# A change to a kernel

A Trainium2 kernel in Tile for eight cores. Each change is traced through the code before it is run; then its result is given, and at the end why.

## The inputs

From the reference program:

~~~python
kernel_name = 'mk_seq_postln_d1_jaxref_r4_cfb98f'
_drawn_inputs = setup_float32
def setup_float32(seed: int=0):
    np.random.seed(seed)
    _w = jnp.asarray
    def _L0_attn_setup():
        import jax, jax.numpy as jnp
        import numpy as np
        B, T, C = (8, 512, 256)
        key = jax.random.key(0)
        ks = jax.random.split(key, 5)
        s_in = 1.0 / np.sqrt(C)
        s3 = 1.0 / np.sqrt(3 * C)
        return {'x': jax.random.normal(ks[0], (B, T, C), dtype=jnp.float32), 'w_attn': jax.random.normal(ks[1], (C, 3 * C), dtype=jnp.float32) * s_in, 'b_attn': jnp.zeros((3 * C,), dtype=jnp.float32), 'w_proj': jax.random.normal(ks[2], (C, C), dtype=jnp.float32) * s_in, 'b_proj': jnp.zeros((C,), dtype=jnp.float32)}
    _L0_attn_in = _L0_attn_setup()
    def _L0_ffn_setup():
        import jax, jax.numpy as jnp
        import numpy as np
        CAPACITY_RATIO = 0.75
        key = jax.random.key(0)
        k1, k2, k3 = jax.random.split(key, 3)
        B, L, D = (4, 2048, 256)
        x = jax.random.normal(k1, (B, L, D), dtype=jnp.float32)
        w_router = jax.random.normal(k2, (D,), dtype=jnp.float32) * 0.02
        w_block = jax.random.normal(k3, (D, D), dtype=jnp.float32) * 0.02
        return {'x': x, 'w_router': w_router, 'w_block': w_block}
    _L0_ffn_in = _L0_ffn_setup()
    _d = {'L0_attn_x': _L0_attn_in['x'], 'L0_attn_w_attn': _L0_attn_in['w_attn'], 'L0_attn_b_attn': _L0_attn_in['b_attn'], 'L0_attn_w_proj': _L0_attn_in['w_proj'], 'L0_attn_b_proj': _L0_attn_in['b_proj'], 'L0_ffn_w_router': _L0_ffn_in['w_router'], 'L0_ffn_w_block': _L0_ffn_in['w_block']}
    _x0 = _d['L0_attn_x']
    _d['L0_attn_x'] = jax.random.normal(jax.random.fold_in(jax.random.key(0), 1), (2, 4096, 256), dtype=_x0.dtype)
    del _x0
    return _d
def setup_float32(seed=0):
    import zlib
    import numpy as np
    out = dict(_drawn_inputs(seed))
    spreads = {'L0_attn_b_attn': (0.0, 0.1), 'L0_attn_b_proj': (0.0, 0.1)}
    factors = {}
    for name, (base, spread) in spreads.items():
        noise = np.random.default_rng([zlib.crc32(name.encode()), seed]).standard_normal(out[name].shape)
        drawn = base * np.exp(spread * noise) if base else spread * noise
        out[name] = jnp.asarray(drawn.astype(out[name].dtype))
    for name, factor in factors.items():
        out[name] = (out[name] * factor).astype(out[name].dtype)
    return out
def setup_inputs():
    return {k: jnp.asarray(v).astype(jnp.bfloat16) for k, v in setup_float32(0).items()}
~~~

## The kernel

This version passes the check below. Lines that stand in the diff are not repeated here, as marked.

~~~python
from concourse import mybir, bass
import concourse.tile as tile
from concourse.libnrt import PhysicalAddress, logical_to_physical_core_id
from concourse.kernels.custom_comms.operand import get_peer_info
F32 = mybir.dt.float32
BF = mybir.dt.bfloat16
I32 = mybir.dt.int32
A = mybir.AluOpType
AF = mybir.ActivationFunctionType
ET = mybir.EngineType
AX = mybir.AxisListType
GROUPS = [list(range(8))]
KSEL = 3072
EPS = 1e-5
VW = 260
GC = 0.044715
GK = 0.7978845608028654
SAFE = 55.0
def input_shard_spec():
    return {}
def _phys(arm, r):
    p = logical_to_physical_core_id(arm.logical - arm.logical % 8 + r, arm.node_id_4, trn_type="TRN2")
    return PhysicalAddress.from_phys(p, node_id=arm.node_id_4) if isinstance(p, int) else p
def kernel(tc, ins, outs):
    nc = tc.nc
    x = ins["L0_attn_x"]
    out = outs[0]
    w_attn, b_attn = ins["L0_attn_w_attn"], ins["L0_attn_b_attn"]
    w_proj, b_proj = ins["L0_attn_w_proj"], ins["L0_attn_b_proj"]
# ... lines 30 to 36 stand in the diff
            tc.psum_pool(name="psM", bufs=1) as psM, \
            tc.manual_schedule():
        pid = nc.sync.partition_id()
        wqk_in = cp.tile([128, 2, 512], BF, name="wqk_in")
        wv_in = cp.tile([128, 2, 256], BF, name="wv_in")
        wp = cp.tile([128, 2, 256], BF, name="wp")
        wblk = cp.tile([128, 2, 256], BF, name="wblk")
        bq = cp.tile([128, 2], BF, name="bq")
        bv = cp.tile([128, 2], BF, name="bv")
        bp = cp.tile([1, 256], BF, name="bp")
        wr = cp.tile([1, 256], BF, name="wr")
        xc = [cp.tile([128, 4, 256], BF, name=f"xc{b}") for b in range(2)]
        xo = [cp.tile([128, 4, 256], BF, name=f"xo{b}") for b in range(2)]
        wa3 = w_attn.rearrange("(h p) n -> p h n", p=128)
        xc_view = [x[b].rearrange("(g r p) c -> r p g c", g=4, r=8, p=128) for b in range(2)]
        xo_view = [x[b].rearrange("(g p r) c -> r p g c", g=4, p=128, r=8) for b in range(2)]
        def ld(t, view):
            nc.sync.dma_start(out=t[:], in_=view[bass.ds(pid, 1)].rearrange("r p g c -> p (r g) c"))
        S.dma_start(out=wqk_in[:], in_=wa3[:, :, 0:512])
        ld(xc[0], xc_view[0])
        ld(xo[0], xo_view[0])
        S.dma_start(out=wv_in[:], in_=wa3[:, :, 512:768])
        nc.sync.dma_start(out=wp[:], in_=w_proj.rearrange("(h p) n -> p h n", p=128))
        ld(xc[1], xc_view[1])
        S.dma_start(out=bq[:], in_=b_attn[0:256].rearrange("(h p) -> p h", p=128))
        ld(xo[1], xo_view[1])
        nc.sync.dma_start(out=bv[:], in_=b_attn[512:768].rearrange("(h p) -> p h", p=128))
        nc.sync.dma_start(out=bp[:], in_=b_proj.rearrange("(o n) -> o n", o=1))
        nc.sync.dma_start(out=wr[:], in_=w_r.rearrange("(o n) -> o n", o=1))
        nc.sync.dma_start(out=wblk[:], in_=w_b.rearrange("(h p) n -> p h n", p=128))
        onesb = cp.tile([128, 128], BF, name="onesb")
        V.memset(onesb[:], 1.0)
        ident = cp.tile([128, 128], BF, name="ident")
        G.affine_select(ident[:], onesb[:], [[-1, 128]], A.is_equal, 0.0, base=0, channel_multiplier=1)
        ones32 = cp.tile([128, 128], F32, name="ones32")
        V.memset(ones32[:], 1.0)
        halfb = cp.tile([128, 1], BF, name="halfb")
        V.memset(halfb[:], 0.5)
        pidv = V.partition_id()
        rtab = cp.tile([128, 8], F32, name="rtab")
        G.iota(rtab[:], [[1, 8]], base=0, channel_multiplier=0, allow_small_or_imprecise_dtypes=True)
        rcol = cp.tile([128, 1], F32, name="rcol")
        V.tensor_copy(rcol[:], rtab[:, bass.ds(pidv, 1)])
        ident32 = cp.tile([128, 128], F32, name="ident32")
        G.affine_select(ident32[:], ones32[:], [[-1, 128]], A.is_equal, 0.0, base=0, channel_multiplier=1)
# ... lines 82 to 90 stand in the diff
        GT = [cp.tile([128, 2, 512], BF, name=f"GT{b}") for b in range(2)]
# ... lines 92 to 310 stand in the diff
        ffn_done = [0, 0]
        for b in range(2):
            G.memset(cnt[b][:], 0.0)
        npb = [0]
        def emit_S(grp):
            b, g, kind, gp = grp
            ps = psS.tile([128, 8, 128], F32, name="s")
            q0 = g * 128
# ... lines 319 to 346 stand in the diff
            if kind == "A":
                if part == 1:
# ... lines 349 to 367 stand in the diff
            V.scalar_tensor_tensor(h_[:], av[:, 0:256], rD[:, 0:1], xb[b][:, g, :], A.mult, A.add)
# ... lines 369 to 386 stand in the diff
            G.tensor_scalar(r2[:], rp[:, 0:1], 2.0, None, A.mult)
            yield
            x1b = wk.tile([128, 256], BF, name="x1b")
            S.activation(x1b[:], h_[:], AF.Identity, bias=nb[:, 0:1], scale=rp[:, 0:1])
            dg = wk.tile([128, 128], F32, name="dg")
            V.tensor_scalar(dg[:], ident32[:], sc[b][e][:, ei:ei + 1], None, A.mult)
            G.tensor_scalar(yu[b][g][:], h_[:], rp[:, 1:2], nb[:, 1:2], A.mult, A.add)
            yield
            pr = psM.tile([128, 128], F32, name="m")
            T.matmul(pr[:], ones32[:], dg[:], start=True, stop=True)
            S.copy(row[b][:, g * 128:(g + 1) * 128], pr[:])
            yield
            pt = psM.tile([128, 2, 128], BF, name="m")
            for h in range(2):
                T.transpose(pt[:, h, :], x1b[:, h * 128:(h + 1) * 128], ident[:])
            x1T = wk.tile([128, 2, 128], BF, name="x1T")
            V.tensor_copy(x1T[:], pt[:])
            yield
            u = psM.tile([128, 256], F32, name="u")
            for h in range(2):
                T.matmul(u[:], x1T[:, h, :], wblk[:, h, :], start=h == 0, stop=h == 1)
            sq = wk.tile([128, 256], F32, name="sq")
            S.activation(sq[:], u[:], AF.Square)
            V.scalar_tensor_tensor(sq[:], sq[:], 1.0 / GC, u[:], A.add, A.mult)
            yield
            th = sq
            S.activation(th[:], sq[:], AF.Tanh, scale=GK * GC)
            yield
            V.scalar_tensor_tensor(th[:], th[:], 1.0, u[:], A.add, A.mult)
            z = wk.tile([128, 256], F32, name="z")
            V.scalar_tensor_tensor(z[:], h_[:], r2[:, 0:1], th[:], A.mult, A.add)
            bs2 = wk.tile([128, 6], F32, name="bs2")
            mv2 = wk.tile([128, 2], F32, name="mv2")
            V.bn_stats(bs2[:], z[:])
            V.bn_aggr(mv2[:], bs2[:])
            rz = wk.tile([128, 1], F32, name="rz")
            nz = wk.tile([128, 1], F32, name="nz")
            G.tensor_scalar(rz[:], mv2[:, 1:2], 4.0 * EPS, None, A.add)
            G.tensor_tensor(rz[:], rz[:], mhalf[:, 0:1], A.pow)
            G.tensor_scalar(nz[:], rz[:], mv2[:, 0:1], -1.0, A.mult, A.mult)
            yield
            ys = z
# ... lines 429 to 486 stand in the diff
                cc.wait_inc(cc.sems[0], inc, acquire=[sx[b][e][:]])
# ... lines 488 to 496 stand in the diff
        def finish(b):
            for n in range(4):
                V.tensor_scalar(sel[b][:, n:n + 1], cnt[b][:, n:n + 1], KSEL - 0.25 - nhalf[b][n], None, A.is_lt)
            ov = out[b].rearrange("(g p r) c -> g p r c", g=4, p=128)
            with tc.collective(replica_groups=GROUPS, shared_outs=[t[:] for t in rb[b]], sems=4, stream=f"send{b}") as cc:
                for g in range(4):
                    V.scalar_tensor_tensor(rb[b][g][:, 0, :], dz[b][g][:], sel[b][:, g:g + 1], yu[b][g][:], A.mult, A.add)
                for arm in tc.SwitchCoreId([ET.Pool, ET.SP]):
                    me = arm.logical % 8
                    root = _phys(arm, 0)
                    if me:
                        p = get_peer_info(arm.pa, root)
                        for g in range(4):
                            cc.remote_dma(rb[b][g][:, me], rb[b][g][:, 0], remote_sem=cc.sems[g], pid=p.peer_pid,
                                          routing_id=p.peer_routing_id, dma_engine_mask=p.peer_dma_mask)
                    else:
                        n = sum(bin(get_peer_info(_phys(arm, r), root).peer_dma_mask).count("1") for r in range(1, 8))
                        cc.wait_entry_barrier(synchronizes=[t[:] for t in rb[b]])
                        for g in range(4):
                            cc.wait_inc(cc.sems[g], n, acquire=[rb[b][g][:]])
                            nc.sync.dma_start(out=ov[g], in_=rb[b][g][:])
            yield
        def advance():
            for gen in list(gens):
                try:
                    next(gen)
                except StopIteration:
                    gens.remove(gen)
        groups = []
        for b in range(2):
            for g in range(4):
                groups += [(b, g, "A", g), (b, g, "B", g)] + [(b, g, "F", gp) for gp in range(g)]
        pend = None
        def run_AV(pend, last):
            pg, pP = pend
            emit_AV(pg, pP, 0, last)
            if pg[2] == "F":
                advance()
            emit_AV(pg, pP, 1, last)
# ... lines 536 to 546 stand in the diff
            advance()
~~~

## The check

Each version is built for the chip and then run in the instruction-level simulator with its race detector on. The run must end, and the outputs must be finite and agree with the reference within bounds. A version can fail by a data race, a semaphore race, a deadlock, NaN or inf, wrong values, a read of memory that it has not written, or a refusal by the build. The simulator fills memory that was never written with NaN and refuses most reads of bytes that still belong to an earlier tile. Tile gives a tile its slot at its first write; tiles of one tag take their slots in the order in which the code first writes them, while other ready work may be reordered; a deadlock over slots is found when the kernel is built.

## Change 1, to the kernel above

~~~diff
--- before.py
+++ after.py
@@ -30,7 +30,7 @@
     w_r, w_b = ins["L0_ffn_w_router"], ins["L0_ffn_w_block"]
     V, S, G, T = nc.vector, nc.scalar, nc.gpsimd, nc.tensor
     with tc.sbuf_pool(name="const", bufs=1) as cp, \
-            tc.sbuf_pool(name="pp", bufs=3) as pp, \
+            tc.sbuf_pool(name="pp", bufs=3) as pp, tc.sbuf_pool(name="cmp", bufs=4) as cmp_, \
             tc.sbuf_pool(name="wk", bufs=2) as wk, tc.sbuf_pool(name="w1", bufs=1) as w1, \
             tc.psum_pool(name="psS", bufs=2) as psS, \
             tc.psum_pool(name="psA", bufs=2) as psA, \
@@ -82,9 +82,15 @@
         mhalf = cp.tile([128, 2], F32, name="mhalf")
         V.memset(mhalf[:], -0.5)
         PB = [cp.tile([128, 4, 128], BF, name=f"PB{i}") for i in range(2)]
-        xTx = [[cp.tile([128, 8, 256], BF, name=f"xTx{b}{g}") for g in range(4)] for b in range(2)]
-        Vx = [[cp.tile([128, 8, VW], BF, name=f"Vx{b}{g}") for g in range(4)] for b in range(2)]
-        nmall = cp.tile([128, 8, 2], F32, name="nmall")
+        mio = w1.tile([128, 4, 64], F32, name="big2")
+        G.iota(mio[:], [[-128, 4], [8, 64]], base=0, channel_multiplier=-1, allow_small_or_imprecise_dtypes=True)
+        riota = cp.tile([128, 128], F32, name="riota")
+        G.iota(riota[:], [[1, 128]], base=0, channel_multiplier=-8, allow_small_or_imprecise_dtypes=True)
+        gtab = cp.tile([128, 4], F32, name="gtab")
+        G.iota(gtab[:], [[1024, 4]], base=0, channel_multiplier=0, allow_small_or_imprecise_dtypes=True)
+        XT = [cp.tile([128, 4, 8, 256], BF, name=f"XT{b}") for b in range(2)]
+        VX = [cp.tile([128, 4, 8, VW], BF, name=f"VX{b}") for b in range(2)]
+        nmall = [cp.tile([128, 8, 1], F32, name=f"nmall{b}") for b in range(2)]
         vo = [cp.tile([128, 4, VW], BF, name=f"vo{b}") for b in range(2)]
         xcT = [cp.tile([128, 4, 2, 128], BF, name=f"xcT{b}") for b in range(2)]
         xoT = [cp.tile([128, 2, 512], BF, name=f"xoT{b}") for b in range(2)]
@@ -92,219 +98,252 @@
         xb = [cp.tile([128, 4, 256], F32, name=f"xb{b}") for b in range(2)]
         xn2 = cp.tile([128, 2, 4], F32, name="xn2")
         nm = cp.tile([128, 2], F32, name="nm")
-        ALL = [t[:] for b in range(2) for t in xTx[b] + Vx[b]] + [nmall[:]]
-        with tc.collective(replica_groups=GROUPS, shared_outs=ALL, sems=17) as cc:
-            sem_of = {}
-            incs = []
-            def bcast(k, dst, src):
-                inc = cc.remote_dma_broadcast_einops(dst[:], src, remote_sem=cc.sems[k], repeat="R p f -> S p R f")
-                incs.append((k, inc, dst))
+        def xT(b, g, j, h):
+            return XT[b][:, g, j, h * 128:(h + 1) * 128]
+        slots = {"m": psM, "u": psM, "s": psS, "av": psA}
+        def pt_(tag, shape, dt):
+            return slots[tag].tile(shape, dt, name=tag)
+        def evac(eng, o, i):
+            V.tensor_copy(o, i) if eng == "v" else S.copy(o, i)
+        def transp_c(b, gp, tag, eng):
+            ps = pt_(tag, [128, 2, 2, 128], BF)
+            for k in range(2):
+                for h in range(2):
+                    T.transpose(ps[:, k, h, :], xc[b][:, 2 * gp + k, h * 128:(h + 1) * 128], ident[:])
+            evac(eng, xcT[b][:, 2 * gp:2 * gp + 2], ps[:])
+        def transp_o(b, h, tag, eng):
+            ps = pt_(tag, [128, 512], BF)
+            for g in range(4):
+                T.transpose(ps[:, g * 128:(g + 1) * 128], xo[b][:, g, h * 128:(h + 1) * 128], ident[:])
+            evac(eng, xoT[b][:, h, :], ps[:])
+        def make_G(b, ch, tag, eng):
+            ps = pt_(tag, [128, 512], F32)
+            for h in range(2):
+                T.matmul(ps[:], wqk[:, h, ch * 128:(ch + 1) * 128], xoT[b][:, h, :], start=h == 0, stop=h == 1)
+            if eng == "v":
+                V.tensor_scalar(GT[b][:, ch, :], ps[:], gb[:, ch:ch + 1], None, A.add)
+            else:
+                S.activation(GT[b][:, ch, :], ps[:], AF.Identity, bias=gb[:, ch:ch + 1])
+        def make_V(b, g, tag, eng):
+            ps = pt_(tag, [128, 256], F32)
+            for h in range(2):
+                T.matmul(ps[:], xcT[b][:, g, h, :], wvp[:, h, :], start=h == 0, stop=h == 1)
+            evac(eng, vo[b][:, g, 0:256], ps[:])
+        def norms(b, engs):
+            for g in range(4):
+                if engs[g] == "v":
+                    junk = wk.tile([128, 256], BF, name="junk")
+                    V.scalar_tensor_tensor(junk[:], xc[b][:, g, :], 1.0, xc[b][:, g, :], A.mult, A.mult, accum_out=xn2[:, b, g:g + 1])
+                else:
+                    junk = wk.tile([128, 256], F32, name="sq")
+                    S.activation(junk[:], xc[b][:, g, :], AF.Square, accum_out=xn2[:, b, g:g + 1])
+            V.tensor_reduce(nm[:, b:b + 1], xn2[:, b, :], axis=AX.X, op=A.max)
+        def bcast(cc, k, dst, src):
+            inc = cc.remote_dma_broadcast_einops(dst, src, remote_sem=cc.sems[k], repeat="R p f -> S p R f")
+            return (k, inc, dst)
+        def send_xT(cc, k, b, g):
+            return bcast(cc, k, XT[b][:, g], xcT[b][:, g, :, :].rearrange("p h n -> p (h n)"))
+        def send_V(cc, k, b, g):
+            return bcast(cc, k, VX[b][:, g], vo[b][:, g, :])
+        def transpose_w(src, col0, tag, eng, name):
+            t = pp.tile([128, 2, 256], BF, name="P")
+            ps = pt_(tag, [128, 2, 256], BF)
+            for dh in range(2):
+                for ch in range(2):
+                    T.transpose(ps[:, dh, ch * 128:(ch + 1) * 128], src[:, ch, col0 + dh * 128: col0 + dh * 128 + 128], ident[:])
+            evac(eng, t[:], ps[:])
+            return t
+        def wprod(o, lT, r_, ch, tag, eng):
+            ps = pt_(tag, [128, 256], F32)
+            for dh in range(2):
+                T.matmul(ps[:], lT[:, dh, ch * 128:(ch + 1) * 128], r_[:, dh, :], start=dh == 0, stop=dh == 1)
+            evac(eng, o[:, ch, :], ps[:])
+        ALL = [XT[0][:], VX[0][:], XT[1][:, 0], VX[1][:, 0], nmall[0][:], nmall[1][:]]
+        mask = cp.tile([128, 4, 64], BF, name="mask")
+        with tc.collective(replica_groups=GROUPS, shared_outs=ALL, sems=9) as cc:
             warm = psM.tile([128, 512], F32, name="m")
-            for _ in range(14):
+            for _ in range(26):
                 T.matmul(warm[:, 0:128], onesb[:], onesb[:], start=True, stop=True)
             V.memset(vo[0][:, :, 256:VW], 1.0)
             V.memset(vo[1][:, :, 256:VW], 1.0)
-            def transp_c(b):
-                ps = psS.tile([128, 4, 2, 128], BF, name="s")
-                for g in range(4):
-                    for h in range(2):
-                        T.transpose(ps[:, g, h, :], xc[b][:, g, h * 128:(h + 1) * 128], ident[:])
-                V.tensor_copy(xcT[b][:, 0:2], ps[:, 0:2])
-                S.copy(xcT[b][:, 2:4], ps[:, 2:4])
-            def send_xT(b, g):
-                bcast(8 * b + g, xTx[b][g], xcT[b][:, g, :, :].rearrange("p h n -> p (h n)"))
-            def send_V(b, g):
-                bcast(8 * b + 4 + g, Vx[b][g], vo[b][:, g, :])
-            def norms(b):
-                for g in range(4):
-                    if g < 2:
-                        junk = wk.tile([128, 256], F32, name="junk")
-                        V.scalar_tensor_tensor(junk[:], xc[b][:, g, :], 1.0, xc[b][:, g, :], A.mult, A.mult, accum_out=xn2[:, b, g:g + 1])
-                    else:
-                        junk = wk.tile([128, 256], F32, name="sq")
-                        S.activation(junk[:], xc[b][:, g, :], AF.Square, accum_out=xn2[:, b, g:g + 1])
-            def transpose_w(src, col0, eng, tag):
-                t = cp.tile([128, 2, 256], BF, name=tag)
-                ps = psM.tile([128, 2, 256], BF, name="m" if eng == "v" else "u")
-                for dh in range(2):
-                    for ch in range(2):
-                        T.transpose(ps[:, dh, ch * 128:(ch + 1) * 128], src[:, ch, col0 + dh * 128: col0 + dh * 128 + 128], ident[:])
-                if eng == "v":
-                    V.tensor_copy(t[:], ps[:])
-                else:
-                    S.copy(t[:], ps[:])
-                return t
-            def transp_o(b):
-                ps = psS.tile([128, 2, 512], BF, name="s")
-                for h in range(2):
-                    for g in range(4):
-                        T.transpose(ps[:, h, g * 128:(g + 1) * 128], xo[b][:, g, h * 128:(h + 1) * 128], ident[:])
-                V.tensor_copy(xoT[b][:, 0, :], ps[:, 0, :])
-                S.copy(xoT[b][:, 1, :], ps[:, 1, :])
-            def make_G(b):
-                ps = psS.tile([128, 2, 512], F32, name="s")
-                for ch in range(2):
-                    for h in range(2):
-                        T.matmul(ps[:, ch, :], wqk[:, h, ch * 128:(ch + 1) * 128], xoT[b][:, h, :], start=h == 0, stop=h == 1)
-                V.tensor_scalar(GT[b][:, 0, :], ps[:, 0, :], gb[:, 0:1], None, A.add)
-                S.activation(GT[b][:, 1, :], ps[:, 1, :], AF.Identity, bias=gb[:, 1:2])
-            def make_V(b):
-                ps = psS.tile([128, 4, 256], F32, name="s")
-                for g in range(4):
-                    for h in range(2):
-                        T.matmul(ps[:, g, :], xcT[b][:, g, h, :], wvp[:, h, :], start=h == 0, stop=h == 1)
-                V.tensor_copy(vo[b][:, 0:2, 0:256], ps[:, 0:2])
-                S.copy(vo[b][:, 2:4, 0:256], ps[:, 2:4])
-            transp_c(0)
-            send_xT(0, 0)
-            send_xT(0, 1)
-            wqT = transpose_w(wqk_in, 0, "v", "wqT")
-            wkT = transpose_w(wqk_in, 256, "s", "wkT")
+            V.tensor_scalar(mask[:], mio[:], rcol[:, 0:1], 0.0, A.add, A.is_lt)
+            V.tensor_scalar(mask[:], mask[:], -30000.0, None, A.mult)
+            norms(0, "vvss")
+            wqT = transpose_w(wqk_in, 0, "m", "v", "wqT")
+            wkT = transpose_w(wqk_in, 256, "u", "s", "wkT")
+            transp_c(0, 0, "av", "v")
+            transp_c(0, 1, "av", "s")
+            incs = [bcast(cc, 8, nmall[0][:], nm[:, 0:1])]
+            incs.append(send_xT(cc, 0, 0, 0))
+            incs.append(send_xT(cc, 1, 0, 1))
             wqk = cp.tile([128, 2, 256], BF, name="wqk")
-            ps = psM.tile([128, 2, 256], F32, name="m")
-            for ch in range(2):
-                for dh in range(2):
-                    T.matmul(ps[:, ch, :], wqT[:, dh, ch * 128:(ch + 1) * 128], wkT[:, dh, :], start=dh == 0, stop=dh == 1)
-            V.tensor_copy(wqk[:, 0, :], ps[:, 0, :])
-            S.copy(wqk[:, 1, :], ps[:, 1, :])
+            wprod(wqk, wqT, wkT, 0, "m", "v")
+            wprod(wqk, wqT, wkT, 1, "u", "s")
+            wvT = transpose_w(wv_in, 0, "s", "v", "wvT")
             gb = cp.tile([128, 2], F32, name="gb")
-            ps = psM.tile([128, 2], F32, name="u")
+            ps = psS.tile([128, 2], F32, name="s")
             for ch in range(2):
                 for dh in range(2):
                     T.matmul(ps[:, ch:ch + 1], wkT[:, dh, ch * 128:(ch + 1) * 128], bq[:, dh:dh + 1], start=dh == 0, stop=dh == 1)
             V.tensor_copy(gb[:], ps[:])
-            transp_o(0)
-            wvT = transpose_w(wv_in, 0, "v", "wvT")
+            transp_o(0, 0, "av", "v")
+            transp_o(0, 1, "av", "s")
             wvp = cp.tile([128, 2, 256], BF, name="wvp")
-            ps = psM.tile([128, 2, 256], F32, name="u")
-            for ch in range(2):
-                for dh in range(2):
-                    T.matmul(ps[:, ch, :], wvT[:, dh, ch * 128:(ch + 1) * 128], wp[:, dh, :], start=dh == 0, stop=dh == 1)
-            V.tensor_copy(wvp[:, 0, :], ps[:, 0, :])
-            S.copy(wvp[:, 1, :], ps[:, 1, :])
-            make_G(0)
-            make_V(0)
-            send_V(0, 0)
-            send_xT(0, 2)
-            send_V(0, 1)
-            send_xT(0, 3)
-            send_V(0, 2)
-            send_V(0, 3)
-            norms(0)
-            norms(1)
-            V.tensor_reduce(nm[:], xn2[:], axis=AX.X, op=A.max)
-            incs.append((16, cc.remote_dma_broadcast_einops(nmall[:], nm[:], remote_sem=cc.sems[16], repeat="R p f -> S p R f"), nmall))
-            transp_c(1)
-            transp_o(1)
-            make_G(1)
-            make_V(1)
-            for g in range(4):
-                send_xT(1, g)
-                send_V(1, g)
-            for k, inc, dst in incs:
-                cc.wait_inc(cc.sems[k], inc, acquire=[dst[:]])
-        mio = w1.tile([128, 4, 64], F32, name="big2")
-        G.iota(mio[:], [[-128, 4], [8, 64]], base=0, channel_multiplier=-1, allow_small_or_imprecise_dtypes=True)
-        mask = cp.tile([128, 4, 64], BF, name="mask")
-        V.tensor_scalar(mask[:], mio[:], rcol[:, 0:1], 0.0, A.add, A.is_ge)
-        riota = cp.tile([128, 128], F32, name="riota")
-        G.iota(riota[:], [[1, 128]], base=0, channel_multiplier=-8, allow_small_or_imprecise_dtypes=True)
+            wprod(wvp, wvT, wp, 0, "m", "v")
+            wprod(wvp, wvT, wp, 1, "u", "s")
+            make_G(0, 0, "s", "v")
+            make_G(0, 1, "s", "s")
+            make_V(0, 0, "av", "v")
+            make_V(0, 1, "av", "s")
+            incs.append(send_V(cc, 4, 0, 0))
+            incs.append(send_V(cc, 5, 0, 1))
+            gm = cp.tile([1, 2], F32, name="gm")
+            def g_norm(b):
+                gsq = w1.tile([128, 2, 512], BF, name="big2")
+                V.tensor_tensor(gsq[:], GT[b][:], GT[b][:], A.mult)
+                ps = psM.tile([1, 512], F32, name="m")
+                for h in range(2):
+                    T.matmul(ps[:], onesb[:, 0:1], gsq[:, h, :], start=h == 0, stop=h == 1)
+                V.tensor_reduce(gm[:, b:b + 1], ps[:], axis=AX.X, op=A.max)
+            flags = [cp.tile([1, 1], I32, name=f"flag{b}") for b in range(2)]
+            def x_norm(b):
+                nx = wk.tile([128, 1], F32, name="nx")
+                V.tensor_reduce(nx[:], nmall[b][:, :, 0], axis=AX.X, op=A.max)
+                ps = psM.tile([1, 128], F32, name="u")
+                T.matmul(ps[:], nx[:], ident32[:], start=True, stop=True)
+                xm = wk.tile([1, 1], F32, name="xm")
+                V.tensor_reduce(xm[:], ps[:], axis=AX.X, op=A.max)
+                V.tensor_tensor(xm[:], xm[:], gm[:, b:b + 1], A.mult)
+                V.tensor_scalar(flags[b][:], xm[:], (SAFE * 16.0) ** 2, None, A.is_gt)
+            cc.wait_inc(cc.sems[8], incs[0][1], acquire=[nmall[0][:]])
+            g_norm(0)
+            make_V(0, 2, "av", "s")
+            make_V(0, 3, "av", "s")
+            incs.append(send_xT(cc, 2, 0, 2))
+            incs.append(send_V(cc, 6, 0, 2))
+            incs.append(send_xT(cc, 3, 0, 3))
+            incs.append(send_V(cc, 7, 0, 3))
+            x_norm(0)
+            for k, inc, dst in incs[1:]:
+                cc.wait_inc(cc.sems[k], inc, acquire=[dst])
         for t in PB:
             G.memset(t[:], 0.0)
-        ps = psM.tile([1, 256], F32, name="m")
-        for dh in range(2):
-            T.matmul(ps[:], bv[:, dh:dh + 1], wp[:, dh, :], start=dh == 0, stop=dh == 1)
-        bias1 = cp.tile([1, 256], F32, name="bias1")
-        V.tensor_tensor(bias1[:], ps[:], bp[:], A.add)
-        ps = psM.tile([128, 256], F32, name="u")
-        T.matmul(ps[:], ones32[0:1, :], bias1[:], start=True, stop=True)
         biasB = cp.tile([128, 256], F32, name="biasB")
-        S.copy(biasB[:], ps[:])
-        wsum = cp.tile([1, 1], F32, name="wsum")
-        wrc = cp.tile([1, 256], F32, name="wrc")
-        V.tensor_reduce(wsum[:], wr[:], axis=AX.X, op=A.add)
-        V.tensor_scalar(wsum[:], wsum[:], 1.0 / 256.0, None, A.mult)
-        V.tensor_scalar(wrc[:], wr[:], wsum[:, 0:1], None, A.subtract)
-        ps = psM.tile([128, 256], F32, name="m")
-        T.matmul(ps[:], ones32[0:1, :], wrc[:], start=True, stop=True)
         wrB = cp.tile([128, 256], F32, name="wrB")
-        S.copy(wrB[:], ps[:])
-        for b in range(2):
-            for g in range(4):
-                G.tensor_tensor(xb[b][:, g, :], xo[b][:, g, :], biasB[:], A.add)
-        gm = cp.tile([1, 2], F32, name="gm")
-        for b in range(2):
-            gsq = w1.tile([128, 2, 512], BF, name="big2")
-            V.tensor_tensor(gsq[:], GT[b][:], GT[b][:], A.mult)
-            ps = psM.tile([1, 512], F32, name="m")
-            for h in range(2):
-                T.matmul(ps[:], onesb[:, 0:1], gsq[:, h, :], start=h == 0, stop=h == 1)
-            V.tensor_reduce(gm[:, b:b + 1], ps[:], axis=AX.X, op=A.max)
-        nx = cp.tile([128, 2], F32, name="nx")
-        V.tensor_reduce(nx[:], nmall[:].rearrange("p r b -> p b r"), axis=AX.X, op=A.max)
-        ps = psM.tile([1, 2, 128], F32, name="u")
-        for b in range(2):
-            T.matmul(ps[:, b, :], nx[:, b:b + 1], ident32[:], start=True, stop=True)
-        xm = cp.tile([1, 2], F32, name="xm")
-        V.tensor_reduce(xm[:], ps[:], axis=AX.X, op=A.max)
-        V.tensor_tensor(xm[:], xm[:], gm[:], A.mult)
-        xm1 = cp.tile([1, 1], F32, name="xm1")
-        V.tensor_reduce(xm1[:], xm[:], axis=AX.X, op=A.max)
-        flag = cp.tile([1, 1], I32, name="flag")
-        V.tensor_scalar(flag[:], xm1[:], (SAFE * 16.0) ** 2, None, A.is_gt)
+        def rows():
+            ps = psM.tile([1, 256], F32, name="m")
+            for dh in range(2):
+                T.matmul(ps[:], bv[:, dh:dh + 1], wp[:, dh, :], start=dh == 0, stop=dh == 1)
+            bias1 = cp.tile([1, 256], F32, name="bias1")
+            V.tensor_tensor(bias1[:], ps[:], bp[:], A.add)
+            wsum = cp.tile([1, 1], F32, name="wsum")
+            wrc = cp.tile([1, 256], F32, name="wrc")
+            V.tensor_reduce(wsum[:], wr[:], axis=AX.X, op=A.add)
+            V.tensor_scalar(wsum[:], wsum[:], 1.0 / 256.0, None, A.mult)
+            V.tensor_scalar(wrc[:], wr[:], wsum[:, 0:1], None, A.subtract)
+            ps = psM.tile([128, 256], F32, name="u")
+            T.matmul(ps[:], ones32[0:1, :], bias1[:], start=True, stop=True)
+            S.copy(biasB[:], ps[:])
+            ps = psM.tile([128, 256], F32, name="m")
+            T.matmul(ps[:], ones32[0:1, :], wrc[:], start=True, stop=True)
+            S.copy(wrB[:], ps[:])
+            for b in range(2):
+                for g in range(4):
+                    G.tensor_tensor(xb[b][:, g, :], xo[b][:, g, :], biasB[:], A.add)
+        rows()
         def slow(b):
-            am = w1.tile([128, 8, 128], F32, name="big1")
+            ri3 = w1.tile([128, 8, 128], F32, name="big1")
             for R in range(8):
-                V.tensor_scalar(am[:, R, :], riota[:], rcol[:, 0:1], -128.0 * R, A.subtract, A.is_gt)
-                V.tensor_scalar(am[:, R, :], am[:, R, :], -1e30, None, A.mult)
-            def scores(g, gp):
-                ps = psS.tile([128, 8, 128], F32, name="s")
-                for hf in range(2):
-                    for h in range(2):
-                        T.matmul(ps[:, 4 * hf:4 * hf + 4, :], GT[b][:, h, g * 128:(g + 1) * 128],
-                                 xTx[b][gp][:, 4 * hf:4 * hf + 4, h * 128:(h + 1) * 128], start=h == 0, stop=h == 1)
-                if gp < g:
-                    return ps
-                sm = w1.tile([128, 8, 128], F32, name="big2")
-                V.tensor_tensor(sm[:], ps[:], am[:], A.add)
-                return sm
-            for g in range(4):
-                mx = wk.tile([128, 4], F32, name="mx")
-                for gp in range(g + 1):
-                    V.tensor_reduce(mx[:, gp:gp + 1], scores(g, gp)[:], axis=AX.XY, op=A.max)
-                nmx = wk.tile([128, 1], F32, name="nmx")
-                V.tensor_reduce(nmx[:], mx[:, 0:g + 1], axis=AX.X, op=A.max)
-                V.tensor_scalar(nmx[:], nmx[:], -1.0 / 16.0, None, A.mult)
-                av = psA.tile([128, 512], F32, name="av")
-                for gp in range(g + 1):
-                    sc_ = scores(g, gp)
+                V.tensor_scalar(ri3[:, R, :], riota[:], 128.0 * R, None, A.add)
+            with tc.For_i(0, 4) as g:
+                mo = wk.tile([128, 1], F32, name="mo")
+                acc = w1.tile([128, 257], F32, name="acc")
+                V.memset(mo[:], -1e30)
+                V.memset(acc[:], 0.0)
+                with tc.For_i(0, 4) as gp:
+                    thr = wk.tile([128, 1], F32, name="thr")
+                    V.tensor_tensor(thr[:], gtab[:, bass.ds(g, 1)], gtab[:, bass.ds(gp, 1)], A.subtract)
+                    V.tensor_tensor(thr[:], thr[:], rcol[:], A.add)
+                    am = w1.tile([128, 8, 128], F32, name="big2")
+                    V.tensor_scalar(am[:], ri3[:], thr[:, 0:1], -1e30, A.is_gt, A.mult)
+                    ps = psS.tile([128, 8, 128], F32, name="s")
+                    for hf in range(2):
+                        for h in range(2):
+                            T.matmul(ps[:, 4 * hf:4 * hf + 4, :], GT[b][:, h, bass.ds(g * 128, 128)],
+                                     XT[b][:, bass.ds(gp, 1), 4 * hf:4 * hf + 4, h * 128:(h + 1) * 128].rearrange("p o r n -> p (o r) n"),
+                                     start=h == 0, stop=h == 1)
+                    V.tensor_tensor(am[:], ps[:], am[:], A.add)
+                    mn = wk.tile([128, 1], F32, name="mn")
+                    V.tensor_reduce(mn[:], am[:], axis=AX.XY, op=A.max)
+                    V.tensor_tensor(mn[:], mn[:], mo[:], A.max)
+                    nmx = wk.tile([128, 1], F32, name="nmx")
+                    V.tensor_scalar(nmx[:], mn[:], -1.0 / 16.0, None, A.mult)
+                    al = wk.tile([128, 1], F32, name="al")
+                    S.activation(al[:], mo[:], AF.Exp, bias=nmx[:, 0:1], scale=1.0 / 16.0)
+                    V.tensor_copy(mo[:], mn[:])
                     Pr = pp.tile([128, 8, 128], BF, name="P")
-                    S.activation(Pr[:], sc_[:], AF.Exp, bias=nmx[:, 0:1], scale=1.0 / 16.0)
+                    S.activation(Pr[:], am[:], AF.Exp, bias=nmx[:, 0:1], scale=1.0 / 16.0)
                     pt = psM.tile([128, 8, 128], BF, name="m")
                     for R in range(8):
                         T.transpose(pt[:, R, :], Pr[:, R, :], ident[:])
                     Pk = pp.tile([128, 8, 128], BF, name="P")
                     V.tensor_copy(Pk[:], pt[:])
+                    av = psA.tile([128, 512], F32, name="av")
                     for R in range(8):
-                        T.matmul(av[:, 0:257], Pk[:, R, :], Vx[b][gp][:, R, 0:257], start=gp == 0 and R == 0,
-                                 stop=gp == g and R == 7, skip_group_check=True)
-                rD = wk.tile([128, 1], F32, name="rDs")
-                V.reciprocal(rD[:], av[:, 256:257])
-                V.scalar_tensor_tensor(xb[b][:, g, :], av[:, 0:256], rD[:, 0:1], xb[b][:, g, :], A.mult, A.add)
+                        T.matmul(av[:, 0:257], Pk[:, R, :], VX[b][:, bass.ds(gp, 1), R, 0:257].rearrange("p o n -> p (o n)"),
+                                 start=R == 0, stop=R == 7, skip_group_check=True)
+                    V.scalar_tensor_tensor(acc[:], acc[:], al[:, 0:1], av[:, 0:257], A.mult, A.add)
+                rs_ = wk.tile([128, 1], F32, name="rDs")
+                V.reciprocal(rs_[:], acc[:, 256:257])
+                xbg = xb[b][:, bass.ds(g, 1), :].rearrange("p o n -> p (o n)")
+                V.scalar_tensor_tensor(xbg, acc[:, 0:256], rs_[:, 0:1], xbg, A.mult, A.add)
             V.memset(GT[b][:], 0.0)
+            V.memset(VX[b][:].rearrange("p g r n -> p (g r) n")[:, :, 0:256], 0.0)
+        def guard(b):
+            fv = nc.values_load(flags[b][0:1, 0:1], min_val=0, max_val=1)
+            with tc.If(fv > 0):
+                slow(b)
+        def prep1():
+            norms(1, "vvss")
+            transp_c(1, 0, "m", "v")
+            yield
+            transp_c(1, 1, "u", "s")
+            transp_o(1, 0, "m", "v")
+            yield
+            transp_o(1, 1, "u", "s")
+            yield
+            make_G(1, 0, "m", "v")
+            make_G(1, 1, "u", "s")
+            yield
+            make_V(1, 0, "m", "v")
+            make_V(1, 1, "u", "s")
+            yield
+            make_V(1, 2, "m", "v")
+            make_V(1, 3, "u", "s")
+            yield
+            g_norm(1)
+            yield
             for g in range(4):
-                V.memset(Vx[b][g][:, :, 0:256], 0.0)
-        fv = nc.values_load(flag[0:1, 0:1], min_val=0, max_val=1, engines=[ET.PE, ET.Activation, ET.DVE])
-        with tc.If(fv > 0):
-            slow(0)
-            slow(1)
+                while g and group_no[0] < 5 + 2 * g:
+                    yield
+                outs_ = [XT[1][:, g], VX[1][:, g]] + ([nmall[1][:]] if g == 0 else [])
+                with tc.collective(replica_groups=GROUPS, shared_outs=outs_, sems=3) as cc:
+                    inc = [send_xT(cc, 0, 1, g), send_V(cc, 1, 1, g)]
+                    if g == 0:
+                        inc.append(bcast(cc, 2, nmall[1][:], nm[:, 1:2]))
+                    for k, n_, dst in inc:
+                        cc.wait_inc(cc.sems[k], n_, acquire=[dst])
+                yield
+            x_norm(1)
+        group_no = [0]
         rb = [[cp.tile([128, 8, 256], BF, name=f"rb{b}{g}") for g in range(4)] for b in range(2)]
         hh = [[cp.tile([128, 256], F32, name=f"hh{b}{g}") for g in range(4)] for b in range(2)]
         yu = [[cp.tile([128, 256], F32, name=f"yu{b}{g}") for g in range(4)] for b in range(2)]
         dz = hh
         row = [cp.tile([128, 512], F32, name=f"row{b}") for b in range(2)]
-        sc = [[cp.tile([128, 2], F32, name=f"sc{b}0"), cp.tile([128, 1], F32, name=f"sc{b}1"), cp.tile([128, 1], F32, name=f"sc{b}2")] for b in range(2)]
-        sx = [[cp.tile([128, 8, 2], F32, name=f"sx{b}0"), cp.tile([128, 8, 1], F32, name=f"sx{b}1"), cp.tile([128, 8, 1], F32, name=f"sx{b}2")] for b in range(2)]
+        NSET = [(4,), (3, 1)]
+        sc = [[cp.tile([128, n], F32, name=f"sc{b}{k}") for k, n in enumerate(NSET[b])] for b in range(2)]
+        sx = [[cp.tile([128, 8, n], F32, name=f"sx{b}{k}") for k, n in enumerate(NSET[b])] for b in range(2)]
         cnt = [cp.tile([128, 4], F32, name=f"cnt{b}") for b in range(2)]
         sel = [cp.tile([128, 4], F32, name=f"sel{b}") for b in range(2)]
         nact = [0, 0]
@@ -319,28 +358,25 @@
             if kind == "F":
                 for j in range(8):
                     for h in range(2):
-                        T.matmul(ps[:, j, :], xTx[b][gp][:, j, h * 128:(h + 1) * 128], GT[b][:, h, q0:q0 + 128], start=h == 0, stop=h == 1)
+                        T.matmul(ps[:, j, :], xT(b, gp, j, h), GT[b][:, h, q0:q0 + 128], start=h == 0, stop=h == 1)
                 P = pp.tile([128, 8, 128], BF, name="P")
                 S.activation(P[:], ps[:], AF.Exp, scale=1.0 / 16.0)
             elif kind == "A":
                 for j in range(4):
                     for h in range(2):
-                        T.matmul(ps[:, j, :], xTx[b][g][:, j, h * 128:(h + 1) * 128], GT[b][:, h, q0:q0 + 128], start=h == 0, stop=h == 1)
+                        T.matmul(ps[:, j, :], xT(b, g, j, h), GT[b][:, h, q0:q0 + 128], start=h == 0, stop=h == 1)
+                T.matmul(ps[:, 0:4, 0:64], ident[:], mask[:], start=False, stop=True, skip_group_check=True)
                 P = pp.tile([128, 4, 128], BF, name="PA")
                 S.activation(P[:], ps[:, 0:4, :], AF.Exp, scale=1.0 / 16.0)
             else:
                 for j in range(4):
                     for h in range(2):
-                        T.matmul(ps[:, j, 0:64], xTx[b][g][:, 4 + j, h * 128:(h + 1) * 128], GT[b][:, h, q0 + 64:q0 + 128], start=h == 0, stop=h == 1)
+                        T.matmul(ps[:, j, 0:64], xT(b, g, 4 + j, h), GT[b][:, h, q0 + 64:q0 + 128], start=h == 0, stop=h == 1)
+                T.matmul(ps[:, 0:4, 0:64], ident[:], mask[:], start=False, stop=True, skip_group_check=True)
                 P = PB[npb[0] % 2]
                 npb[0] += 1
                 S.activation(P[:, :, 64:128], ps[:, 0:4, 0:64], AF.Exp, scale=1.0 / 16.0)
             return P
-        def emit_mask(grp, P):
-            if grp[2] == "A":
-                V.tensor_tensor(P[:, :, 0:64], P[:, :, 0:64], mask[:], A.mult)
-            elif grp[2] == "B":
-                V.tensor_tensor(P[:, :, 64:128], P[:, :, 64:128], mask[:], A.mult)
         avt = {}
         def emit_AV(grp, P, part, last):
             b, g, kind, gp = grp
@@ -349,19 +385,19 @@
                     return
                 avt[b, g] = psA.tile([128, 512], F32, name="av")
                 for j in range(4):
-                    T.matmul(avt[b, g][:, 0:257], P[:, j, :], Vx[b][g][:, j, 0:257], start=j == 0, stop=False, skip_group_check=True)
+                    T.matmul(avt[b, g][:, 0:257], P[:, j, :], VX[b][:, g, j, 0:257], start=j == 0, stop=False, skip_group_check=True)
             elif kind == "B":
                 if part == 1:
                     return
                 for j in range(4):
-                    T.matmul(avt[b, g][:, 0:257], P[:, j, :], Vx[b][g][:, 4 + j, 0:257], start=False, stop=last and j == 3, skip_group_check=True)
+                    T.matmul(avt[b, g][:, 0:257], P[:, j, :], VX[b][:, g, 4 + j, 0:257], start=False, stop=last and j == 3, skip_group_check=True)
             else:
                 for j in range(4 * part, 4 * part + 4):
-                    T.matmul(avt[b, g][:, 0:257], P[:, j, :], Vx[b][gp][:, j, 0:257], start=False, stop=last and j == 7, skip_group_check=True)
+                    T.matmul(avt[b, g][:, 0:257], P[:, j, :], VX[b][:, gp, j, 0:257], start=False, stop=last and j == 7, skip_group_check=True)
         gens = []
         def post(b, g):
             av = avt[b, g]
-            e, ei = (0, g) if g < 2 else (g - 1, 0)
+            e, ei = (1, 0) if (b, g) == (1, 3) else (0, g)
             rD = wk.tile([128, 1], F32, name="rD")
             V.reciprocal(rD[:], av[:, 256:257])
             h_ = hh[b][g]
@@ -369,18 +405,18 @@
             bs = wk.tile([128, 6], F32, name="bs")
             mv = wk.tile([128, 2], F32, name="mv")
             V.bn_stats(bs[:], h_[:])
+            junk = wk.tile([128, 256], BF, name="junk")
+            dot = wk.tile([128, 1], F32, name="dot")
+            V.scalar_tensor_tensor(junk[:], h_[:], 1.0, wrB[:], A.mult, A.mult, accum_out=dot[:])
             V.bn_aggr(mv[:], bs[:])
             vv = wk.tile([128, 2], F32, name="vv")
             V.tensor_scalar(vv[:, 0:1], mv[:, 1:2], EPS, None, A.add)
             V.tensor_scalar(vv[:, 1:2], mv[:, 1:2], (4.0 + EPS) / 4.0, EPS * EPS / 4.0, A.mult, A.add)
-            junk = wk.tile([128, 256], F32, name="junk")
-            dot = wk.tile([128, 1], F32, name="dot")
-            V.scalar_tensor_tensor(junk[:], h_[:], 1.0, wrB[:], A.mult, A.mult, accum_out=dot[:])
             rp = wk.tile([128, 2], F32, name="rp")
             nb = wk.tile([128, 2], F32, name="nb")
             G.tensor_tensor(rp[:], vv[:], mhalf[:], A.pow)
             G.tensor_tensor(sc[b][e][:, ei:ei + 1], dot[:], rp[:, 0:1], A.mult)
-            if g >= 1:
+            if ei == NSET[b][e] - 1:
                 gens.append(exch(b, e))
             G.tensor_scalar(nb[:], rp[:], mv[:, 0:1], -1.0, A.mult, A.mult)
             r2 = wk.tile([128, 1], F32, name="r2")
@@ -429,58 +465,42 @@
             S.activation(ys[:], z[:], AF.Identity, bias=nz[:, 0:1], scale=rz[:, 0:1])
             G.tensor_tensor(dz[b][g][:], ys[:], yu[b][g][:], A.subtract)
             ffn_done[b] += 1
-        def col(b, R, g):
-            return sx[b][0][:, R, g:g + 1] if g < 2 else sx[b][g - 1][:, R, 0:1]
-        def count(b, cms, lo, hi):
-            n0, n1 = lo // 128, hi // 128
+        def count(b, cms):
             pc = psM.tile([128, 4], F32, name="m")
+            n0, n1 = min(c[2] for c in cms), max(c[3] for c in cms)
             for n in range(n0, n1):
-                for i, (cm, w) in enumerate(cms):
-                    T.matmul(pc[:, n:n + 1], cm[:, (n - n0) * 128:(n - n0 + 1) * 128], w[:, 0:1], start=i == 0, stop=i == len(cms) - 1)
+                mine = [c for c in cms if c[2] <= n < c[3]]
+                for i, (cm, w, lo, hi) in enumerate(mine):
+                    T.matmul(pc[:, n:n + 1], cm[:, (n - lo) * 128:(n - lo + 1) * 128], w[:, 0:1], start=i == 0, stop=i == len(mine) - 1)
             V.tensor_tensor(cnt[b][:, n0:n1], cnt[b][:, n0:n1], pc[:, n0:n1], A.add)
-        def cmp_old(b, e):
-            g = e + 1
-            for k in range(e):
-                n = 2 if k == 0 else 1
-                cm = w1.tile([128, 8 * n, 128], BF, name=f"big{n}")
-                sxf = sx[b][k][:].rearrange("p r n -> p (r n)")
-                eng = V
-                eng.tensor_tensor(cm[:], row[b][:, g * 128:(g + 1) * 128].unsqueeze(1).to_broadcast([128, 8 * n, 128]),
-                                  sxf.unsqueeze(2).to_broadcast([128, 8 * n, 128]), A.is_lt)
-                yield
-                count(b, [(cm[:, i, :], onesb) for i in range(8 * n)], g * 128, (g + 1) * 128)
-        def cmp_new(b, e, per):
-            gs = (0, 1) if e == 0 else (e + 1,)
-            hi = 128 * (e + 2)
-            cols = [col(b, R, g) for g in gs for R in range(8)]
-            pend = None
+        nhalf = [[0.0] * 4, [0.0] * 4]
+        def compare(b, cols, lo, hi, per):
+            pend = [None, None]
             i = 0
-            while cols or pend:
+            w = (hi - lo) * 128
+            cols = list(cols)
+            while cols or any(pend):
                 nxt = []
                 for eng in per[i % len(per)]:
                     if not cols:
                         break
-                    s = cols.pop()
-                    cm = pp.tile([128, 512], BF, name="cm" + eng)
-                    if eng == "v":
-                        V.tensor_scalar(cm[:, 0:hi], row[b][:, 0:hi], s, None, A.is_lt)
-                        nxt.append((cm, onesb))
-                    elif eng == "g":
-                        G.tensor_scalar(cm[:, 0:hi], row[b][:, 0:hi], s, None, A.is_lt)
-                        nxt.append((cm, onesb))
+                    s = cols.pop(0)
+                    cm = cmp_.tile([128, 512], BF, name="cm" + eng)
+                    src = row[b][:, lo * 128:hi * 128]
+                    if eng == "s":
+                        S.activation(cm[:, 0:w], src, AF.Sign, bias=s, scale=-1.0)
+                        nxt.append((cm, halfb, lo, hi))
+                        for n in range(lo, hi):
+                            nhalf[b][n] += 64.0
                     else:
-                        S.activation(cm[:, 0:hi], row[b][:, 0:hi], AF.Sign, bias=s, scale=-1.0)
-                        nxt.append((cm, halfb))
-                        for n in range(hi // 128):
-                            nhalf[b][n] += 64.0
-                if pend:
-                    count(b, pend, 0, hi)
-                pend = nxt
+                        (V if eng == "v" else G).tensor_scalar(cm[:, 0:w], src, s, None, A.is_lt)
+                        nxt.append((cm, onesb, lo, hi))
+                done = pend.pop(0)
+                if done:
+                    count(b, done)
+                pend.append(nxt)
                 i += 1
                 yield
-        nhalf = [[0.0] * 4, [0.0] * 4]
-        old_done = {}
-        new_done = {}
         def exch(b, e):
             with tc.collective(replica_groups=GROUPS, shared_outs=[sx[b][e][:]], sems=1) as cc:
                 inc = cc.remote_dma_broadcast_einops(sx[b][e][:], sc[b][e][:], remote_sem=cc.sems[0], repeat="R p f -> S p R f")
@@ -488,9 +508,16 @@
             yield
             yield
             yield
-            yield from cmp_old(b, e)
-            yield from cmp_new(b, e, [["v", "g", "v"], ["v", "s", "v"]])
-            if e == 2:
+            def cols(k):
+                return [sx[b][k][:, R, n:n + 1] for n in range(NSET[b][k]) for R in range(8)]
+            if b == 0:
+                yield from compare(0, cols(0), 0, 4, ["vvs", "vvg"])
+            elif e == 0:
+                yield from compare(1, cols(0), 0, 3, ["vvs", "vvg"])
+            else:
+                yield from compare(1, cols(0), 3, 4, ["vvvsvv"])
+                yield from compare(1, cols(1), 0, 4, ["vvvvvsss"])
+            if e == len(NSET[b]) - 1:
                 while ffn_done[b] < 4:
                     yield
                 yield from finish(b)
@@ -536,11 +563,16 @@
             if last:
                 gens.append(post(pg[0], pg[1]))
             advance()
-        for grp in groups:
+        gens.append(prep1())
+        for k, grp in enumerate(groups):
+            group_no[0] = k
+            if k == 0:
+                guard(0)
+            elif grp == (1, 0, "A", 0):
+                guard(1)
             P = emit_S(grp)
             if pend is not None:
                 run_AV(pend, grp[:2] != pend[0][:2])
-            emit_mask(grp, P)
             pend = (grp, P)
         run_AV(pend, True)
         while gens:
~~~

### Trace

1. The hunks, in order.
 - Pools: a new pool `cmp_` with `bufs=4`.
 - Constants: `mio` and `riota` move up, and `gtab` is new. `XT`/`VX` become one tile per batch, and `nmall` one per batch.
 - Prologue: helpers take tags m, u, s, av; one collective with 9 semaphores sends batch 0. `mask` becomes additive, -30000 where `is_lt`.
 - Slow path: `slow` uses `For_i` loops, behind `guard(b)` with `flags[b]`. `prep1` sends batch 1 through four small collectives.
 - Exchange sets: `NSET = [(4,), (3, 1)]`.
 - `emit_S`: a matmul of `ident` with `mask` into `ps[:, 0:4, 0:64]`; `emit_mask` goes away.
 - `post`: `junk` becomes BF and moves; `e, ei` change.
 - Counting: `count` takes ranges, `compare` replaces `cmp_old`/`cmp_new`, with tags `cmv`, `cms`, `cmg` in `cmp_`.
 - Main loop: `guard`, `prep1`, `group_no`.

2. Early constants. Is `rcol` written before `mask` reads it? `V.tensor_copy(rcol[:], ...)` stands in the unchanged lines before this hunk, and `mio` is written by `G.iota` before the `V.tensor_scalar`. `big2` is shared by `mio`, `gsq`, `am`. `mio`'s only reader is the mask line, emitted before `g_norm(0)` writes `gsq`. Closed.

3. Weights in tag P (`bufs=3`). `wqT`, `wkT`, `wvT` take three slots. The last readers are `wprod(wqk, ...)`, the `gb` matmuls and `wprod(wvp, ...)`, all emitted before the first `emit_S`. The fourth P tile waits for work that needs no later P. Closed.

4. Prologue collective. Semaphores: 0 to 3 for xT, 4 to 7 for V, 8 for the norms, nine used of `sems=9`. `incs[0]` is waited at `cc.sems[8]`, the rest in `incs[1:]`: eight entries, each on its own semaphore. `ALL` also names `XT[1][:, 0]` and `VX[1][:, 0]`, which are sent only later. Closed for counts; how the entry barrier treats these is not printed.

5. `prep1`. For g=1 the wait is until `group_no[0]` reaches 7, for g=3 until 11. `groups` has 28 entries, 14 per batch, so `(1, 0, "A", 0)` is k=14. `advance()` keeps running up to there, so batch 1's transfers are emitted first as far as printed lines show; part of `run_AV` is printed, the lines after it are not. `group_no` is assigned before the generator first runs. Closed.

6. Mask matmul. Kind A writes four slices `ps[:, j, :]` of 512 B, together one 2 KiB bank. Each j opens with `start=h == 0`. The Trainium skill's PSUM page says a first-matmul flag clears the written bits of the whole bank on the quadrants written, leaving the data.
 - First trip, j=0: slice 0 complete, bits set.
 - j=1: its start clears slice 0's bits. Likewise j=2 and j=3.
 - Afterwards only slice 3 has bits set.
 `T.matmul(ps[:, 0:4, 0:64], ident[:], mask[:], start=False, ...)` then adds on j=3 and overwrites j=0, 1, 2 with 0 or -29952 or so. Those scores are lost, and `Exp` gives 1 or 0. Kind B has the same strides and the same loss. `skip_group_check=True` silences a check but sets no bit. This is a finite error, on diagonal groups of every tile. It stands, but only appears in a run.

7. `compare` for batch 0. `per = ["vvs", "vvg"]` is walked by character: two v per trip. With `pend = [None, None]`, `count` of trip 0 is emitted in trip 2, after trip 2's writes. v0,v1 (trip 0), v2,v3 (trip 1) fill four slots; v4 (trip 2) needs v0's last matmul. Does that close a loop? Trip 0's matmuls read only trip 0's tiles, so PE can do them while V waits. The next trip's pc needs `count` 0's add, which stands after v4 and v5, both of which need only `count` 0. Closed. Batch 1, e=0 uses the same pattern.

8. `compare(1, cols(0), 3, 4, ["vvvsvv"])`. 24 columns, 6 per trip: 4 trips with five v each. Trip 0: v0..v3 fill the slots, v4 needs v0. With one chunk, n=3, v0 has a single matmul, the first of `count` 0, so v4 can follow it. Trip 2's v10 takes the slot of v6, read in `count` 1. `count` 1's `pc` is tag m of `psM`, `bufs=1`, so it waits for `count` 0's `V.tensor_tensor` add. That add is written after v10..v14 in V's code. In code order V holds v10 before the add: a cycle. Whether the add could move ahead is left open here, so this one is not certain.

9. `compare(1, cols(1), 0, 4, ["vvvvvsss"])`. `NSET[1][1]` is 1, so eight columns, all in one trip: v0..v4 on `cmv`, three on `cms`. `cmv` has four slots. v4's first write needs v0's slot, hence v0's last reader. In `count`, n is the outer loop, 0 to 3, and `mine` holds all eight tiles:
 - n=0 reads v0, v1, v2, v3, v4, then the three s tiles;
 - n=1, 2, 3 repeat this.
 v0's last read is in n=3. It stands behind n=0's read of v4 on PE, in the same `pc` tile. So v4 waits for v0's n=3 read, and that read waits behind a matmul that reads v4. Could reordering help? It would have to lift v0's n=1, 2, 3 matmuls, each with `start` in the same bank, over the unfinished accumulation of n=0; nothing in the code offers that order. Does a second use of the slot come earlier? No: `pend` is empty, so this trip is the first. The cycle closes.

10. Weighing. Step 9 is a slot cycle on five `cmv` tiles against four slots, found while building. Step 8 points the same way on the code's order. Step 6 would give wrong values, but needs a run. The build is met first, so the forecast is a deadlock.

Verdict before the run: it deadlocks (chance of passing: 4 in 100).

### Result

The version deadlocked.

~~~text
concourse.bass_interp.DeadlockException: Deadlock detected!
Tile m_4512 (needed by I-4513, InstMatmult from kernel.py::474) is waiting for a slot of tag 'm' (without tag= or offset=, a tile's tag is its name) of pool 'psM' (bufs=1); all of that tag's slots are held by m_4464.
Tile cmv_4462 (needed by I-4463, InstTensorScalarPtr from kernel.py::496) is waiting for a slot of tag 'cmv' (without tag= or offset=, a tile's tag is its name) of pool 'cmp' (bufs=4); all of that tag's slots are held by cmv_4452, cmv_4454, cmv_4456, cmv_4460.
If the tiles on a line above must be live at the same time, raise bufs= for their tag or give some of them another tag.
Core 0, ins I-4474, InstTensorTensor from kernel.py::475 deadlocked waiting for instruction I-4463, InstTensorScalarPtr from kernel.py::496 to start in instruction I-4474
Core 0, ins I-4477, InstTensorScalarPtr from kernel.py::496 deadlocked waiting for instruction I-4474, InstTensorTensor from kernel.py::475 to start in instruction I-4477
Core 0, ins I-4477, InstTensorScalarPtr from kernel.py::496 deadlocked waiting for instruction I-4463, InstTensorScalarPtr from kernel.py::496 to start in instruction I-4477
Core 0, ins I-4479, InstTensorScalarPtr from kernel.py::496 deadlocked waiting for instruction I-4477, InstTensorScalarPtr from kernel.py::496 to start in instruction I-4479
Core 0, ins I-4488, InstTensorScalarPtr from kernel.py::451 deadlocked waiting for instruction I-4487, InstTensorScalarPtr from kernel.py::496 to start in instruction I-4488
Core 0, ins I-4490, InstTensorScalarPtr from kernel.py::453 deadlocked waiting for instruction I-4488, InstTensorScalarPtr from kernel.py::451 to complete in instruction I-4490
Core 0, ins I-4493, InstBNStats from 
~~~

## Trying a fix

This is the loop of step 8, one trip earlier. `cmv_4462`, the fifth v tile of a `vvvsvv` trip, waits on four `cmv` slots; their reader `m_4512` waits for `m_4464`, whose add I-4474 stands behind I-4463. Both wide patterns, step 9's too, need two v per trip. Step 6 is mended too.

~~~diff
--- before.py
+++ after.py
@@ -366,5 +366,5 @@
                     for h in range(2):
                         T.matmul(ps[:, j, :], xT(b, g, j, h), GT[b][:, h, q0:q0 + 128], start=h == 0, stop=h == 1)
-                T.matmul(ps[:, 0:4, 0:64], ident[:], mask[:], start=False, stop=True, skip_group_check=True)
+                    T.matmul(ps[:, j, 0:64], ident[:], mask[:, j, :], start=False, stop=True, skip_group_check=True)
                 P = pp.tile([128, 4, 128], BF, name="PA")
                 S.activation(P[:], ps[:, 0:4, :], AF.Exp, scale=1.0 / 16.0)
@@ -373,5 +373,5 @@
                     for h in range(2):
                         T.matmul(ps[:, j, 0:64], xT(b, g, 4 + j, h), GT[b][:, h, q0 + 64:q0 + 128], start=h == 0, stop=h == 1)
-                T.matmul(ps[:, 0:4, 0:64], ident[:], mask[:], start=False, stop=True, skip_group_check=True)
+                    T.matmul(ps[:, j, 0:64], ident[:], mask[:, j, :], start=False, stop=True, skip_group_check=True)
                 P = PB[npb[0] % 2]
                 npb[0] += 1
@@ -516,6 +516,6 @@
                 yield from compare(1, cols(0), 0, 3, ["vvs", "vvg"])
             else:
-                yield from compare(1, cols(0), 3, 4, ["vvvsvv"])
-                yield from compare(1, cols(1), 0, 4, ["vvvvvsss"])
+                yield from compare(1, cols(0), 3, 4, ["vvs", "vvg"])
+                yield from compare(1, cols(1), 0, 4, ["vvs", "vvg"])
             if e == len(NSET[b]) - 1:
                 while ffn_done[b] < 4:
~~~

With two v tiles per trip, trips 0 and 1 fill the four slots, and trip 2 needs only count 0, whose bank is freed by an add that stands earlier on V. The mask now follows each slice's own matmuls, while that slice's bits are set. No SBUF is added. The remaining risk is a race or wrong value in the split collectives or the `If` with its loops, which the deadlock hid; a pass is somewhat likelier than not. Chance of passing: 60 in 100.

The patched version passed the check.

The run confirms that the patched version builds and agrees with the reference; it was not run on a chip. The patch cures the slot ring by writing fewer tiles per trip. Its mask hunks were not tested alone. "one trip earlier" is false: the write stuck in trip 0, two trips before step 8's v10. That both patterns "need two v per trip" is too strict: step 9's eight columns go in one trip, and four v tiles there would fit the four `cmv` slots. Given up are the wide trips: 24 columns now take eight writing trips instead of four, eight columns three instead of one. Another place is `bufs=4` of `cmp_`.

## Why change 1 failed

The rule comes from the message and the printed code: where `tc.manual_schedule()` makes each engine issue in the written order, as here, a trip must not write more tiles of a tag than there are slots already free, plus those freed by counts whose PSUM slot does not wait for an add queued behind the trip's own writes. Before the change `cmp_new` wrote at most two v tiles per trip into three `cmv` slots, so the writes of a first trip waited for no count of their own. Moving `count(b, done)` ahead of the writes would not be enough alone, since trip 0 emits no count.

On a chip. The build stops while the instructions are being ordered, so no program exists and nothing reaches a chip.

The trace in hindsight. The right kind of failure, partly by a wrong cause: step 10 rests on step 9's "vvvvvsss", which is emitted after the stuck trip; its cycle was not reached. Step 8 was nearer, with the right `compare` and the `m` slot, but is false at "so v4 can follow it": the first matmul of `count` 0 also needs an `m` slot, held until an add that is queued behind v4's own write. The trace treated each `compare` alone, though the `exch(1, 0)` generator was still emitting counts. Step 8's doubt was whether the add of `count` 0 "could move ahead"; that add was never reached, but another `count` add did not move ahead of the waiting write. Step 5 is false in saying that lines of `run_AV` and after it are not printed: they stand in the last hunk, and its conclusion holds with them. Step 6's lost scores were not run; the patched version adds the mask to each slice right after that slice's own matmuls, so it lacks that fault.

To carry over. When interleaved generators share a PSUM tag and an SBUF tag with few slots, count the tiles one trip writes before any count frees one, and check whose add on the same engine holds the PSUM slot meanwhile, including that of a generator still draining.
